# A change to a kernel

A Trainium2 kernel in raw Bass. Each change is traced through the code before it is run; then its result is given, and at the end why.

## The inputs

The reference program's inputs, by name, type and shape:

~~~text
x: float32 [6250, 256]
src: int32 [100000]
dst: int32 [100000]
edge_weight: float32 [100000]
L0_gnn_W: float32 [256, 256]
L0_gnn_b: float32 [256]
L0_mix_Wq: float32 [256, 256]
L0_mix_Wkv: float32 [512, 256]
L0_mix_Wproj: float32 [256, 256]
L0_mix_bproj: float32 [256]
L0_ffn_Wg: float32 [8, 256]
L0_ffn_bg: float32 [8]
L0_ffn_W1: float32 [8, 1024, 256]
L0_ffn_b1: float32 [8, 1024]
L0_ffn_W2: float32 [8, 256, 1024]
L0_ffn_b2: float32 [8, 256]
~~~

## The kernel

This version passes the check below. Parts that the changes do not touch are left out, as marked.

~~~python
import numpy as np
import concourse.bass as bass
from concourse import mybir
from contextlib import ExitStack
F32, F16, I32, U32, U16 = (mybir.dt.float32, mybir.dt.float16, mybir.dt.int32, mybir.dt.uint32, mybir.dt.uint16)
ALU = mybir.AluOpType
ACT = mybir.ActivationFunctionType
AX = mybir.AxisListType
P = 128
N, D = 6250, 256
NT = -(-N // P)
TAIL = N - (NT - 1) * P
NP = NT * P
E = 100000
EF = E // P
ER = E - EF * P
GT, NG = 28, 28
EC = GT * NG
RUN, SC, PC = 8, 32, 4
KG, RPT = SC // RUN, P // RUN
RUNS = (E + NG * NT * (RUN - 1)) // RUN
ETM = (RUNS + NT * (RPT - 1)) // RPT
UG, HG, OG, BG, LEAD = 12, 8, 4, 3, 6
GAIN = 6
ET = -(-ETM // (2 * UG)) * 2 * UG
assert EC > EF and GT * P + NT * (RUN - 1) <= SC * P
NE, H, TOP = 8, 1024, 2
MT = (TOP * N + NE * (P - 1)) // P
HB = H // P
DH = D // P
HEAD = 32
EPS = 1e-5
DEN_MIN = 1e-6
MISC = 3888
REC = 2440
CH = DH * NE * H // 1024
ROW = 2 * D + 2 * NE
class Arena:
    def __init__(self, t, cols):
        self.t, self.at, self.cols = t, 0, cols
    def take(self, n, dt=F32):
        words = n if dt in (F32, I32, U32) else -(-n // 2)
        words += words % 2
        a = self.t[:, self.at:self.at + words]
        self.at += words
        assert self.at <= self.cols, (self.at, self.cols)
        return (a if dt == F32 else a.bitcast(dt))[:, 0:n]
class Core:
    pass
def part_of(at, n):
    return slice(at, at + n) if isinstance(at, int) else bass.ds(at, n)
def matrix(a, n, m):
    return a.rearrange("p (n m) -> p n m", n=n, m=m)
class Chain:
    def __init__(self, e, sem):
        self.e, self.sem, self.n, self.k = e, sem, 0, 0
    def enter(self, i, per):
        self.before = self.n + self.k
        self.n, self.k, self.per = self.before + i * per, 0, per
    def leave(self, trips):
        assert self.k == self.per, (self.k, self.per)
        self.n, self.k = self.before + trips * self.per, 0
    def add(self, ins):
        self.k += 1
        ins.then_inc(self.sem, 1)
    def sync(self):
        self.e.wait_ge(self.sem, self.n + self.k)
    def link(self, ins):
        self.add(ins)
        self.sync()
def build(nc, A, out):
    ctx = ExitStack()
    with ctx:
        c = Core()
        c.sem = nc.alloc_semaphore
        sb = lambda name, n, dt=F32: ctx.enter_context(nc.sbuf_tensor(name, [P, n], dt))
        c.acc = sb("acc", NT * D)
        c.big = sb("big", 4 * 8192)
        c.rec = sb("rec", REC, I32)
        c.pos = sb("pos", ET, I32)
        c.misc = sb("misc", MISC)
        k = Arena(sb("consts", 656), 656)
        c.ident = k.take(P)
        c.ident16 = k.take(P, F16)
        c.before = k.take(P, F16)
        c.column = k.take(P)
        c.idx = [k.take(UG, I32) for _ in range(2)]
        c.valid = k.take(1)
        c.column16 = k.take(P, F16)
# ... lines 90 to 93 left out
        ps = ctx.enter_context(nc.psum_tensor("ps", [P, 8 * 512], F32))
        c.bank = [ps[:, 512 * i:512 * i + 512] for i in range(8)]
        c.wide = [ps[:, 1024 * i:1024 * i + 1024] for i in range(4)]
        wide16 = c.big[:, :].bitcast(F16)
# ... lines 98 to 101 left out
        dram = lambda name, shape, dt=F32: nc.dram_tensor(name, shape, dt).ap()
# ... lines 103 to 116 left out
    def __init__(self, j, u, more=True):
        self.j, self.u, self.i, self.more = j, u, j * 4 + u, more
        self.fresh = isinstance(j, int) and j == 0
    def next(self):
        return Turn(self.j + self.u // 3, (self.u + 1) % 4)
def fours(e, steps, body):
    assert steps % 4 == 0
    for u in range(4):
        body(Turn(0, u))
    with e.Fori(1, steps // 4 - 1) as j:
        for u in range(4):
            body(Turn(j, u))
    for u in range(4):
        body(Turn(steps // 4 - 1, u, u < 3))
def rank(nc, c, A):
# ... lines 132 to 159 left out
    masks = [ring.take(SC * GT, U16) for _ in range(2)]
    assert ring.at <= NT * EC // 2 and cleared < NT
    pairs = pieces.bitcast(I32)[:, :, :, 0]
    prod32 = [p.bitcast(I32) for p in prod]
# ... lines 164 to 170 left out
    most2, clamp, s_f, both = (big.take(4) for _ in range(4))
# ... lines 172 to 187 left out
    prefix = [c.wide[u] for u in (1, 2, 0)]
    firsts, begins, diffs = c.bank[4][:, 0:NG], c.bank[4][:, 64:65], c.bank[4][:, 128:128 + NG]
    sort_ps = [c.bank[u][:, 0:PC * SC] for u in range(2)]
    tr_ps = [c.bank[4 + u][:, 0:D] for u in range(2)]
    z_ps = [c.bank[6 + u][:, 0:D] for u in range(2)]
    dest_at = matrix(c.bank[6][:, 0:2 * NG * KG], NG * KG, 2)
    Z = NT // (NG // 4)
    SHARE = ((0, 1), (2, 3), (4, 5), (6,))
    def passed(e, sem, s, m):
        if not (s.fresh and m < 2):
            e.wait_ge(sem, s.j * Z + (m if m == 0 else m - 1))
    def stored(e, sems, s, m):
        if m >= 2:
            e.wait_ge(sems[m % 2], 64 * s.j + 16 * (m // 2) if m % 2 == 0 else 48 * s.j + 16 * (m // 2))
        elif not s.fresh:
            e.wait_ge(sems[m], 16 * (4 - m) * s.j)
    S = lambda name: c.sem("rank_" + name)
# ... lines 205 to 222 left out
    KR = SC * P // RUN
    with nc.Block(no_gpsimd_drain=True) as block:
# ... lines 225 to 244 left out
            def store(s):
                for m in SHARE[s.u]:
                    e.wait_ge(s_xt, s.j * Z + m + 1)
                    e.dma_start(c.xT_d[bass.ds((s.j * Z + m) * P, P), :].rearrange("p (h n) -> p h n", h=DH),
                                xT[m % 2]).then_inc(s_xs[m % 2], 16)
                for m in SHARE[s.u]:
                    e.wait_ge(s_zo, s.j * Z + m + 1)
                    e.dma_start(c.z_d[bass.ds((s.j * Z + m) * P, P), :], zo[m % 2]).then_inc(s_zs[m % 2], 16)
# ... lines 253 to 293 left out
            def indicate(n):
                if n >= 2:
                    e.wait_ge(s_dest, n - 1)
                e.tensor_scalar(ind[n % 2], kio, first_run[:, n:n + 1], None, ALU.is_ge).then_inc(s_ind, 1)
# ... lines 298 to 307 left out
            def scatter(s):
                e.wait_ge(s_what, s.i + 1)
                for n in range(KG):
                    k = s.i * KG + n
                    e.indirect_dma_start(out=c.rec_d, out_offset=bass.IndirectOffsetOnAxis(ap=to[:, k:k + 1], axis=0),
                                         in_=what[s.u][:, n * RUN * PC:(n + 1) * RUN * PC],
                                         in_offset=None).then_inc(s_sc[s.u], 16)
# ... lines 315 to 319 left out
        def _(e):
# ... lines 321 to 344 left out
            e.wait_ge(s_mt, 1)
            v.link(e.tensor_reduce(clamp[0:2, 0:1], c.bank[7][0:2, 0:P], AX.X, ALU.max))
            v.link(e.tensor_scalar(clamp[0:2, 0:1], clamp[0:2, 0:1], 2.0 ** -60, 2.0 ** 60, ALU.max, ALU.min))
            v.link(e.tensor_scalar(bits[0:2, 0:1], clamp[0:2, 0:1].bitcast(I32), 0x7F800000, None, ALU.bitwise_and))
# ... lines 349 to 352 left out
            e.wait_ge(s_mb, 1)
            v.add(e.tensor_copy(c.gscale, c.bank[7][:, 256:258]))
            v.link(e.tensor_copy(both, c.bank[7][:, 256:260]))
            e.tensor_tensor(c.gain, both[:, 2:3], both[:, 3:4], ALU.mult).then_inc(s_scale, 1)
            e.wait_ge(s_cnt, 1)
# ... lines 358 to 437 left out
            def column(s):
                across = lambda a: a.rearrange("p (n a) -> p n a", a=1)
                e.tensor_tensor(col_hot[s.u % 2], one(col_no).to_broadcast([P, GT, SC]),
                                across(col16[:, part_of(s.i * GT, GT)]).to_broadcast([P, GT, SC]), ALU.is_equal).then_inc(s_col, 1)
# ... lines 442 to 490 left out
            def norm(s, m):
                passed(e, s_tr, s, m)
                at = s.j * Z + m
                e.activation(xn[m % 2], c.acc3[:, part_of(at, 1), :], ACT.Identity, bias=c.nbias[:, part_of(at, 1)],
                             scale=c.rstd[:, part_of(at, 1)]).then_inc(s_xn, 1)
            def turned(s, m):
                e.wait_ge(s_tr, s.j * Z + m + 1)
                passed(e, s_z, s, m)
                stored(e, s_xs, s, m)
                e.copy(xT[m % 2], matrix(tr_ps[m % 2], DH, P)).then_inc(s_xt, 1)
            def high(s, m):
                e.wait_ge(s_z, s.j * Z + m + 1)
                stored(e, s_zs, s, m)
                e.activation(zo[m % 2][:, 0:D], z_ps[m % 2], ACT.Copy, scale=c.gscale[:, 1:2]).then_inc(s_zh, 1)
            for m in SHARE[0]:
                norm(Turn(0, 0), m)
            def mask(s):
                e.wait_ge(s_col, s.i + 1)
                if not (s.fresh and s.u < 2):
                    e.wait_ge(s_prod, s.i - 1)
                e.activation(matrix(masks[s.u % 2], GT, SC), col_hot[s.u % 2], ACT.Copy, scale=65535.0).then_inc(s_mask, 1)
# ... lines 512 to 514 left out
            def evict(s):
                e.wait_ge(s_sorted, s.i + 1)
                if not s.fresh:
                    e.wait_ge(s_sc[s.u], 16 * KG * s.j)
                e.copy(what[s.u].rearrange("p (c k) -> p c k", k=PC),
                       matrix(sort_ps[s.u % 2], PC, SC).rearrange("p k c -> p c k")).then_inc(s_what, 1)
            def sorting(s):
                for m in SHARE[s.u]:
                    turned(s, m)
                for m in SHARE[s.u]:
                    high(s, m)
                if s.more:
                    n = s.next()
                    for m in SHARE[n.u]:
                        norm(n, m)
                    mask(n)
                evict(s)
            fours(e, NG, sorting)
        @block.tensor
        def _(e):
# ... lines 535 to 546 left out
            e.wait_ge(s_max, 2)
            e.transpose(c.bank[7][0:2, 0:P], most2[:, 0:2], c.ident).then_inc(s_mt, 1)
            e.wait_ge(s_mr, 1)
            e.matmul(c.bank[7][:, 256:260], ones_row[0:2, :], both[0:2, :], start=True, stop=True).then_inc(s_mb, 1)
            e.wait_ge(s_runs, 1)
            e.matmul(firsts, before_f, fresh_runs, start=True, stop=True)
# ... lines 553 to 555 left out
            def turn(s, m):
                e.wait_ge(s_xn, s.j * Z + m + 1)
                passed(e, s_xt, s, m)
                for h in range(DH):
                    l = e.transpose(tr_ps[m % 2][:, h * P:h * P + P], xn[m % 2][:, h * P:h * P + P], c.ident)
                l.then_inc(s_tr, 1)
            def z(s, m):
                e.wait_ge(s_xt, s.j * Z + m + 1)
                passed(e, s_zo, s, m)
                for h in range(DH):
                    l = e.matmul(z_ps[m % 2], xT[m % 2][:, h, :], wz[:, h, :], start=h == 0, stop=h == DH - 1)
                l.then_inc(s_z, 1)
            def places(b):
                if b >= 3:
                    e.wait_ge(s_pos, b - 2)
                for x, y in cols:
                    e.matmul(prefix[b % 3][:, x:y], c.before, onehot[:, b, x:y], start=True, stop=False)
                for part in (lo16, hi16):
                    for x, y in cols:
                        l = e.matmul(prefix[b % 3][:, x:y], pick1[:, b, :], part[:, x:y], start=False, stop=part is hi16)
                l.then_inc(s_pre, 1)
            def reach(g):
                e.wait_ge(s_ind, g + 1)
                for n in range(KG):
                    l = e.matmul(dest_at[:, g * KG + n, :], ind[g % 2][:, n * P:n * P + P], dd16[:, g, :], start=True, stop=True)
                l.then_inc(s_dest, 1)
# ... lines 582 to 594 left out
            def gather(s):
                u = s.u % 2
                e.wait_ge(s_prod, s.i + 1)
                e.wait_ge(s_hots, s.i + 1)
                if not (s.fresh and s.u < 2):
                    e.wait_ge(s_what, s.i - 1)
                for n in range(GT):
                    l = e.matmul(matrix(sort_ps[u], PC, SC), slot_hot[u][:, :, n], prod[u][:, n, :, :],
                                 start=n == 0, stop=n == GT - 1)
                l.then_inc(s_sorted, 1)
            def sorting(s):
                for m in SHARE[s.u]:
                    turn(s, m)
                for m in SHARE[s.u]:
                    z(s, m)
                gather(s)
            fours(e, NG, sorting)
class Step:
    def __init__(self, j, u, more=True):
        self.j, self.u, self.more, self.i = j, u, more, j * 2 + u
        self.zero = isinstance(j, int) and j == u == 0
        self.fresh = isinstance(j, int) and j == 0
    def next(self):
        return Step(self.j + self.u, 1 - self.u)
    def later(self, n):
        return Step(self.j + n // 2, self.u, self.more)
    def prev(self):
        return Step(self.j - 1 + self.u, 1 - self.u)
def paired(e, steps, body, chain=None, per=0):
    assert steps % 2
    body(Step(0, 0))
    body(Step(0, 1))
    with e.Fori(1, steps // 2) as j:
        if chain:
            chain.enter(j - 1, 2 * per)
        for u in range(2):
            body(Step(j, u))
    if chain:
        chain.leave(steps // 2 - 1)
    body(Step(steps // 2, 0, False))
def edges(c):
    return matrix(c.rec[:, 0:2 * ET].bitcast(F16), ET, 4)
def collect(nc, c):
    misc = Arena(c.big, 32768)
    TR = -(-ET // P)
    loaded = [misc.take(P * PC, F16) for _ in range(TR)]
    q_i, dst_i = (misc.take(ET, I32) for _ in range(2))
    parts = [c.bank[k][:, :].bitcast(F16)[:, 0:ET] for k in range(PC)]
    S = lambda name: c.sem("collect_" + name)
    s_load, s_blk, s_tr, s_v, s_q, s_w = map(S, ("load", "blk", "tr", "vector", "q", "w"))
# ... lines 645 to 647 left out
        def _(e):
            for r in range(TR):
                k = min(P, ET - r * P)
                e.dma_start(loaded[r][0:k, :], c.rec_d[r * P * RPT:(r * P + k) * RPT, :].rearrange(
                    "(t s) w -> t (s w)", s=RPT)).then_inc(s_load, 16)
            e.dma_start(c.pos[0:1, :], c.blk_d).then_inc(s_blk, 16)
            e.wait_ge(s_blk, 16)
        @block.tensor
        def _(e):
            e.wait_ge(s_load, 16 * TR)
            for k in (1, 0, 2, 3):
                for r in range(TR):
                    n = min(P, ET - r * P)
                    l = e.transpose(parts[k][:, r * P:r * P + n], matrix(loaded[r], P, PC)[0:n, :, k], c.ident16[0:n, 0:n])
                l.then_inc(s_tr, 1)
        @block.scalar
        def _(e):
            e.wait_ge(s_tr, 1)
            e.copy(q_i, parts[1]).then_inc(s_q, 1)
            for k in (2, 3):
                e.wait_ge(s_tr, k + 1)
                e.copy(marks[:, :, k], parts[k]).then_inc(s_w, 1)
        @block.vector
        def _(e):
            v = Chain(e, s_v)
            e.wait_ge(s_q, 1)
            v.add(e.tensor_scalar(dst_i, q_i, 7, None, ALU.logical_shift_right))
            v.link(e.tensor_scalar(q_i, q_i, P - 1, None, ALU.bitwise_and))
            e.wait_ge(s_tr, 2)
            v.add(e.scalar_tensor_tensor(out=marks.bitcast(U16)[:, :, 0], in0=parts[0], scalar=4.0, in1=dst_i,
                                         op0=ALU.mult, op1=ALU.add))
            v.add(e.tensor_copy(marks[:, :, 1], q_i))
            e.wait_ge(s_w, 2)
            v.sync()
def graph(nc, c, A):
    misc, more = Arena(c.misc, MISC), Arena(c.rec, REC)
    more.t = c.rec[:, :].bitcast(F32)
    more.at = 2 * ET
    rows = [misc.take(2 * D, F16) for _ in range(UG)]
    near = [matrix(misc.take(UG * 3), UG, 3) for _ in range(2)]
    hot = [matrix((misc if k < 5 else more).take(2 * P, F16), 2, P) for k in range(HG)]
    same = [(more if k else misc).take(P, F16) for k in range(OG)]
    marks = edges(c)
    CW, CN = 512, 32
    big = Arena(c.big, CN * CW)
    raw1 = c.big[:, CN * CW:2 * CN * CW]
    staged = [raw1[:, (CN - 4 + u) * CW:(CN - 3 + u) * CW] for u in range(4)]
    staged_last = [c.rec[:, u * CW:(u + 1) * CW].bitcast(F32) for u in (0, 1, 2, 0)]
    raw2 = [big.take(CW) for _ in range(4)]
    wq, wk, wv, wp = (matrix(big.take(DH * D), DH, D) for _ in range(4))
    xT = [matrix(big.take(D), DH, P) for _ in range(4)]
    turned = [big.take(D) for _ in range(2)]
    ex = [big.take(D) for _ in range(2)]
    kf, qf = [big.take(D) for _ in range(2)], [matrix(big.take(D), DH, P) for _ in range(2)]
    vo = [matrix(big.take(DH * (P + 1)), DH, P + 1) for _ in range(2)]
    sums = matrix(big.take(DH * (P + 4)), DH, P + 4)
    heads, head = big.take(P), big.take(4)
    den, a = big.take(NE), big.take(D)
    aT = matrix(big.take(D), DH, P)
    bias, added, ones, zeros = big.take(D), big.take(D), big.take(P), big.take(D + 4)
    most, biases = big.take(2 * CN), big.take(NE * HB)
    most2, clamp, s_f, both = (big.take(4) for _ in range(4))
    bits = big.take(2, I32)
    flat = {k: A[k].rearrange("p a b -> p (a b)") for k in ("w1T", "w2T")}
    turns, LOOPS, B0, L0, L1 = ET // UG, ET // (2 * UG), 13, 27, 32
    tiles_of = lambda at: min(2 * UG, ETM - at * 2 * UG)
    assert UG < tiles_of(LOOPS - 1)
    M2, M9, LAST = 8, 16, 25
    assert 4 * B0 >= NT + 3 and 4 * (L0 - B0) >= NT + 5 and L1 + 5 <= LOOPS and 24 * L1 >= 3 * CW // 2
    out_ps = [c.bank[k][:, 0:D] for k in range(BG)]
    ctx_ps, tr_ps = matrix(c.bank[3][:, 0:DH * (P + 1)], DH, P + 1), c.bank[3][:, 0:D]
    k_ps, q_ps = [c.bank[4 + u][:, 0:D] for u in range(2)], [matrix(c.bank[4 + u][:, 0:D], DH, P) for u in range(2)]
    v_ps, pj_ps = c.bank[6][:, 0:D], c.bank[7][:, 0:D]
    nd_ps = matrix(c.bank[6][:, 0:DH * (P + 4)], DH, P + 4)
    most_ps, bias_ps = c.bank[5], c.bank[7][:, 0:D]
    S = lambda name: c.sem("graph_" + name)
    s_near, s_idx, s_g, s_same, s_hot = map(S, ("near", "idx", "gpsimd", "same", "hot"))
    s_row, s_mm, s_add = ([S(f"{name}{k}") for k in range(UG)] for name in ("row", "mm", "add"))
    s_w, s_w2, s_ones, s_v, s_b1, s_bias, s_added = map(S, ("weights", "weights2", "ones", "vector", "b1", "bias", "added"))
    s_x = [S(f"x{k}") for k in range(4)]
    s_k, s_kr, s_ke, s_kf, s_vz, s_vo, s_vend, s_ctx, s_bd = map(S, (
        "k", "k_relu", "k_exp", "kf", "vz", "vo", "vend", "ctx", "sums"))
    s_q, s_qr, s_qe, s_qf = map(S, ("q", "q_relu", "q_exp", "qf"))
    s_nd, s_den, s_inv, s_at, s_tr, s_aT, s_pj, s_mix = map(S, ("nd", "den", "inverse", "at", "tr", "aT", "pj", "mix"))
    s_raw1, s_raw2, s_red = [S(f"raw1_{k}") for k in range(4)], [S(f"raw2_{k}") for k in range(4)], S("reduced")
    s_staged, s_last = [S(f"staged{k}") for k in range(4)], [S(f"last{k}") for k in range(3)]
    s_bmax, s_mt, s_mr, s_mb, s_scale, s_hi, s_lo = map(S, ("most", "most_t", "most_r", "most_b", "scale", "hi", "lo"))
    idx = c.idx
    first = lambda q: isinstance(q, int) and q == 0
    def live(s):
        return not isinstance(s, int) or 0 <= s < NT
    def wait(e, sem, n):
        if not (isinstance(n, int) and n <= 0):
            e.wait_ge(sem, n)
    def loops(e, body):
        for at, end in ((0, 1), (1, M2), (M2, B0 - 1), (B0 - 1, B0), (B0, B0 + 1), (B0 + 1, M9), (M9, LAST), (LAST, LAST + 1),
                        (LAST + 1, L0), (L0, L0 + 4), (L0 + 4, L1), (L1, L1 + 3), (L1 + 3, L1 + 4), (L1 + 4, LOOPS - 1),
                        (LOOPS - 1, LOOPS)):
            if end - at == 1:
                body(at, at)
            else:
                with e.Fori(at, end) as j:
                    body(j, at)
    def weight(layer, n, m):
        if layer == 0:
            return c.w1[n][:, part_of(m * CW, CW)]
        return c.w2_parts[:, part_of(m * (CW // D), CW // D), n, :]
    def unsplit(layer, at, h, u, m):
        if layer == 0:
            return raw1[:, part_of(m * CW, CW)]
        n = 2 * h + u
        return matrix(staged_last[n - 4] if at == L1 + 3 and n >= 4 else staged[n % 4], CW // D, D)
    with nc.Block(no_gpsimd_drain=True) as block:
        @block.sync
        def _(e):
            e.dma_start(wk, A["kv_wT"][:, :, 0:D]).then_inc(s_w, 16)
            e.dma_start(wv, A["kv_wT"][:, :, D:2 * D]).then_inc(s_w, 16)
            e.dma_start(bias[0:1, :], A["proj_b"]).then_inc(s_w, 16)
            e.dma_start(bias[1:2, :], A["gnn_b"]).then_inc(s_w, 16)
            def block_of_x(s, u):
                e.dma_start(xT[u], c.xT_d[part_of(s * P, P), :].rearrange("p (h n) -> p h n", h=DH)).then_inc(s_x[u], 16)
            def w1_chunk(m, u, free):
                if free:
                    e.wait_ge(s_red, m - 3)
                e.dma_start(raw1[:, part_of(m * CW, CW)], flat["w1T"][:, part_of(m * CW, CW)]).then_inc(s_raw1[u], 16)
            def w2_chunk(m, u):
                e.wait_ge(s_red, CN + m - 3)
                e.dma_start(raw2[u], flat["w2T"][:, part_of(m * CW, CW)]).then_inc(s_raw2[u], 16)
            for u in range(4):
# ... lines 777 to 810 left out
            def stage(m, to, sem):
                e.dma_start(to, flat["w2T"][:, part_of(m * CW, CW)]).then_inc(sem, 16)
# ... lines 813 to 820 left out
            for u in range(4):
                if u == 3:
                    e.wait_ge(s_lo, 2 * CN - 3)
                stage(CN - 4 + u, staged_last[u], s_last[u % 3])
        def gather(e, q, u, tiles=UG):
            for k in range(tiles):
                if k == 0:
                    e.wait_ge(s_idx, q + 1)
                if not first(q):
                    e.wait_ge(s_mm[k], q)
                e.indirect_dma_start(out=rows[k], out_offset=None, in_=c.z_d,
                                     in_offset=bass.IndirectOffsetOnAxis(ap=idx[u][:, k:k + 1], axis=0)).then_inc(s_row[k], 16)
        @block.gpsimd
        def _(e):
            for q in range(turns - 1):
                gather(e, q, q % 2)
            gather(e, turns - 1, 1, tiles_of(LOOPS - 1) - UG)
        @block.scalar
        def _(e):
            def fetch(q, u):
                if not first(q) and not (isinstance(q, int) and q == 1):
                    e.wait_ge(s_mm[UG - 1], q - 1)
                e.copy(idx[u], marks.bitcast(U16)[:, part_of(q * UG, UG), 0]).then_inc(s_idx, 1)
                e.copy(near[u], marks[:, part_of(q * UG, UG), 1:4]).then_inc(s_near, 1)
            def weigh(j, t):
                n = j * (2 * UG) + t
                wait(e, s_same, n + 1)
                k, q = (t - HG) % UG, j * 2 + (t - HG) // UG
                wait(e, s_mm[k], q + 1)
                for half in range(2):
                    e.activation(hot[t % HG][:, half, :], same[t % OG], ACT.Copy,
                                 scale=near[t // UG][:, t % UG, 1 + half:2 + half]).then_inc(s_hot, 1)
            def features(h, k, s):
                u = 1 - h % 2
# ... lines 855 to 857 left out
                if k == 3 and live(s - 1):
                    e.wait_ge(s_kr, s)
                    wait(e, s_kf, s - 2)
                    e.activation(ex[u], turned[u], ACT.Exp, scale=-1.0).then_inc(s_ke, 1)
                if k == 4 and live(s - 1):
                    o = vo[u]
                    e.wait_ge(s_vz, s)
                    wait(e, s_ctx, s - 2)
                    if isinstance(s, int) and s == NT:
                        for m in range(DH):
# ... lines 868 to 871 left out
            def attention(h, k, b):
# ... lines 873 to 884 left out
                if k == 4 and live(b - 3):
                    e.wait_ge(s_tr, b - 2)
                    wait(e, s_pj, b - 3)
                    e.copy(aT, matrix(tr_ps, DH, P)).then_inc(s_aT, 1)
            def weights(j, at, h, k, layer, base):
# ... lines 890 to 903 left out
            def turn(j, at):
                for t in range(tiles_of(at)):
                    h, k = t // 6, t % 6
                    if at < B0:
# ... lines 908 to 912 left out
                    elif L1 <= at < L1 + 4:
                        weights(j, at, h, k, 1, L1)
                    if t % UG == 6:
                        if t // UG == 0:
                            fetch(j * 2 + 1, 1)
                        elif at < LOOPS - 1:
                            fetch(j * 2 + 2, 0)
                    weigh(j, t)
# ... lines 921 to 923 left out
        def compare(e, j, t):
            wait(e, s_hot, 2 * (j * (2 * UG) + t - OG + 1))
            e.tensor_scalar(same[t % OG], c.column16, near[t // UG % 2][:, t % UG, 0:1], None, ALU.is_equal).then_inc(s_same, 1)
        @block.vector
        def _(e):
# ... lines 929 to 938 left out
            def features(h, k, s):
                u = 1 - h % 2
                if k == 3 and live(s - 1):
                    e.wait_ge(s_ke, s)
                    wait(e, s_ctx, s - 2)
                    e.scalar_tensor_tensor(out=kf[u], in0=k_ps[u], scalar=1.0, in1=ex[u],
                                           op0=ALU.add, op1=ALU.max).then_inc(s_kf, 1)
# ... lines 946 to 952 left out
            def attention(h, k, b):
                u = 1 - h % 2
                if k == 3 and live(b - 1):
                    e.wait_ge(s_qe, b)
                    wait(e, s_nd, b - 2)
                    e.scalar_tensor_tensor(out=qf[u], in0=q_ps[u], scalar=1.0, in1=matrix(ex[u], DH, P),
                                           op0=ALU.add, op1=ALU.max).then_inc(s_qf, 1)
                if k == 1 and live(b - 2):
                    e.wait_ge(s_nd, b - 1)
                    wait(e, s_tr, b - 2)
                    e.tensor_scalar(matrix(den, DH, 4), nd_ps[:, :, P:P + 4], DEN_MIN, None, ALU.max).then_inc(s_den, 1)
                    e.wait_ge(s_den, b - 1)
# ... lines 965 to 970 left out
            def add_bias(s):
                rows_of = c.acc3[:, part_of(s, 1), :]
                if isinstance(s, int) and s == 0:
                    e.wait_ge(s_bias, 2)
                e.tensor_tensor(rows_of, rows_of, added.rearrange("p (a d) -> p a d", a=1), ALU.add).then_inc(s_added, 1)
                e.wait_ge(s_added, s + 1)
            def add_mix(b):
                e.wait_ge(s_pj, b + 1)
                rows_of = c.acc3[:, part_of(b, 1), :]
                e.tensor_tensor(rows_of, rows_of, pj_ps.rearrange("p (a d) -> p a d", a=1), ALU.add).then_inc(s_mix, 1)
                e.wait_ge(s_mix, b + 1)
            def most_of(j, at, h, k):
                if k == 4:
                    m = j * 4 + h
                    if at < M2:
                        e.wait_ge(s_raw1[h], 16 * (j + 1))
                        part = raw1[:, part_of(m * CW, CW)]
                    else:
                        e.wait_ge(s_raw2[h], 16 * (j - M2 + 1))
                        part = raw2[h]
                    e.tensor_reduce(most[:, part_of(m, 1)], part, AX.X, ALU.max, apply_absolute_value=True).then_inc(s_red, 1)
# ... lines 992 to 995 left out
                    v.add(e.tensor_reduce(most2[:, 0:1], most[:, 0:CN], AX.X, ALU.max))
                    v.add(e.tensor_reduce(most2[:, 1:2], most[:, CN:2 * CN], AX.X, ALU.max))
                    v.link(e.tensor_reduce(clamp[:, 2:3], biases, AX.X, ALU.max, apply_absolute_value=True))
                    e.tensor_tensor(most2[:, 0:1], most2[:, 0:1], clamp[:, 2:3], ALU.max).then_inc(s_bmax, 1)
                if k == 5 and h == 2:
                    e.wait_ge(s_mt, 1)
                    v.link(e.tensor_reduce(clamp[0:2, 0:1], most_ps[0:2, 0:P], AX.X, ALU.max))
                    v.link(e.tensor_scalar(clamp[0:2, 0:1], clamp[0:2, 0:1], 2.0 ** -60, 2.0 ** 60, ALU.max, ALU.min))
                    v.link(e.tensor_scalar(bits[0:2, 0:1], clamp[0:2, 0:1].bitcast(I32), 0x7F800000, None, ALU.bitwise_and))
                    v.add(e.tensor_scalar(s_f[0:2, 0:1].bitcast(I32), bits[0:2, 0:1], -1.0, 257.0 * 2 ** 23, ALU.mult, ALU.add))
                    v.link(e.tensor_scalar(s_f[0:2, 1:2].bitcast(I32), bits[0:2, 0:1], 3.0 * 2 ** 23, None, ALU.subtract))
                    v.add(e.tensor_scalar(both[0:2, 0:2], c.ident[0:2, 0:2], s_f[0:2, 0:1], None, ALU.mult))
                    e.tensor_scalar(both[0:2, 2:4], c.ident[0:2, 0:2], s_f[0:2, 1:2], None, ALU.mult).then_inc(s_mr, 1)
                if k == 5 and h == 3:
                    e.wait_ge(s_mb, 1)
                    v.link(e.tensor_copy(c.scale, most_ps[:, 256:258]))
                    v.link(e.tensor_copy(c.descale, most_ps[:, 258:260]))
                    v.link(e.tensor_tensor(c.descale[:, 1:2], c.descale[:, 0:1], c.descale[:, 1:2], ALU.mult))
                    e.nop().then_inc(s_scale, 1)
            def weights(j, at, h, k, layer, base):
                if k in (2, 5):
                    u = k // 5
                    m = (j - base) * 8 + 2 * h + u
                    e.wait_ge(s_hi, m + 1 + CN * layer)
                    e.scalar_tensor_tensor(out=weight(layer, 1, m), in0=unsplit(layer, at, h, u, m), scalar=c.scale[:, layer:layer + 1],
                                           in1=weight(layer, 0, m), op0=ALU.mult, op1=ALU.subtract).then_inc(s_lo, 1)
            def turn(j, at):
                _, starts = nc.values_load_multi_w_load_instructions(
                    c.pos[0:1, part_of(j * (2 * UG), 2 * UG)], engines=[mybir.EngineType.DVE], min_val=0, max_val=(NT - 1) * D,
                    skip_runtime_bounds_check_because="a count of at most NT - 1 ends, times D")
                for t in range(tiles_of(at)):
                    q, k, n = j * 2 + t // UG, t % UG, t + LEAD
                    h, x = t // 6, t % 6
                    s, b = j * 4 + h, (j - B0) * 4 + h
                    if n == UG or n == 2 * UG and at < LOOPS - 1:
                        e.wait_ge(s_near, j * 2 + n // UG + 1)
                    if n < tiles_of(at) or at < LOOPS - 1:
                        compare(e, j, n)
                    if at < B0:
                        features(h, x, s)
                    elif at < L0:
                        attention(h, x, b)
                        if at == LAST:
                            scales(h, x)
                    elif at < L0 + 4:
                        weights(j, at, h, x, 0, L0)
                    elif L1 <= at < L1 + 4:
                        weights(j, at, h, x, 1, L1)
                    if at < M9:
                        most_of(j, at, h, x)
                    rows_of = c.acc[:, bass.ds(starts[t], D)]
                    if k:
                        e.wait_ge(s_add[k - 1], q + 1)
                    elif not first(q):
                        e.wait_ge(s_add[UG - 1], q)
                    if at < B0 and x == 5 and live(s):
                        add_bias(s)
                    if B0 <= at < L0 and x == 0 and live(b - 4):
                        add_mix(b - 4)
                    e.wait_ge(s_mm[k], q + 1)
                    e.scalar_tensor_tensor(out=rows_of, in0=out_ps[t % BG], scalar=c.gain, in1=rows_of,
                                           op0=ALU.mult, op1=ALU.add).then_inc(s_add[k], 1)
            e.wait_ge(s_bias, 1)
            e.tensor_copy(added, bias_ps).then_inc(s_bias, 1)
            e.wait_ge(s_near, 1)
            for n in range(LEAD):
                compare(e, 0, n)
            loops(e, turn)
        @block.tensor
        def _(e):
            def features(j, h, k, s):
                if k == 0 and live(s - 2):
                    e.wait_ge(s_kf, s - 1)
                    e.wait_ge(s_vo, s - 1)
                    for m in range(DH):
                        l = e.matmul(ctx_ps[:, m, :], kf[h % 2][:, m * P:m * P + P], vo[h % 2][:, m, :], start=False, stop=False)
                    l.then_inc(s_ctx, 1)
                    if isinstance(s, int) and s - 2 == NT - 1:
                        e.matmul(ctx_ps, zeros[:, 0:P], matrix(zeros[:, 0:DH * (P + 1)], DH, P + 1), start=False, stop=True).then_inc(s_ctx, 1)
                if k == 1 and live(s):
                    e.wait_ge(s_x[h], 16 * (j + 1))
                    wait(e, s_kf, s - 1)
                    for x in range(DH):
                        l = e.matmul(k_ps[h % 2], xT[h][:, x, :], wk[:, x, :], start=x == 0, stop=x == 1)
                    l.then_inc(s_k, 1)
                if k == 3 and live(s):
                    wait(e, s_vo, s)
                    for x in range(DH):
                        l = e.matmul(v_ps, xT[h][:, x, :], wv[:, x, :], start=x == 0, stop=x == 1)
                    l.then_inc(s_vz, 1)
            def attention(j, h, k, b):
                if k == 0 and live(b - 2):
                    if isinstance(b, int) and b == 2:
                        e.wait_ge(s_bd, 1)
                    e.wait_ge(s_qf, b - 1)
                    wait(e, s_at, b - 2)
                    for m in range(DH):
                        l = e.matmul(nd_ps[:, m, :], qf[h % 2][:, m, :], sums[:, m, :], start=True, stop=True)
                    l.then_inc(s_nd, 1)
                if k == 1 and live(b):
                    e.wait_ge(s_x[h], 16 * (j - B0 + NT // 4 + (2 if h == 0 else 1)))
                    if isinstance(b, int) and b == 0:
                        e.wait_ge(s_w2, 32)
                    if isinstance(b, int) and b < 2:
                        e.wait_ge(s_kf, NT)
                    else:
                        e.wait_ge(s_qf, b - 1)
                    for m in range(DH):
                        for x in range(DH):
                            l = e.matmul(q_ps[h % 2][:, m, :], wq[:, x, m * P:m * P + P], xT[h][:, x, :], start=x == 0, stop=x == 1)
                    l.then_inc(s_q, 1)
                if k == 3 and live(b - 2):
                    e.wait_ge(s_at, b - 1)
                    wait(e, s_aT, b - 2)
                    for m in range(DH):
                        l = e.transpose(tr_ps[:, m * P:m * P + P], a[:, m * P:m * P + P], c.ident)
                    l.then_inc(s_tr, 1)
                if k == 5 and live(b - 3):
                    e.wait_ge(s_aT, b - 2)
                    wait(e, s_mix, b - 3)
                    for m in range(DH):
                        l = e.matmul(pj_ps, aT[:, m, :], wp[:, m, :], start=m == 0, stop=m == DH - 1)
                    l.then_inc(s_pj, 1)
            def scales(h, k):
                if k == 3 and h == 2:
                    e.wait_ge(s_bmax, 1)
                    e.transpose(most_ps[0:2, 0:P], most2[:, 0:2], c.ident).then_inc(s_mt, 1)
                if k == 3 and h == 3:
                    e.wait_ge(s_mr, 1)
                    e.matmul(most_ps[:, 256:260], ones[0:2, :], both[0:2, :], start=True, stop=True).then_inc(s_mb, 1)
            def product(j, t):
                q, k = j * 2 + t // UG, t % UG
                e.wait_ge(s_hot, 2 * (j * 2 * UG + t + 1))
                e.wait_ge(s_row[k], 16 * (q + 1))
                wait(e, s_add[(k - BG) % UG], j * 2 + (t - BG) // UG + 1)
                o, w = out_ps[t % BG], hot[t % HG]
                e.matmul(o, w[:, 0, :], rows[k][:, 0:D], start=True, stop=False)
                e.matmul(o, w[:, 0, :], rows[k][:, D:2 * D], start=False, stop=False)
                e.matmul(o, w[:, 1, :], rows[k][:, 0:D], start=False, stop=True).then_inc(s_mm[k], 1)
            def turn(j, at):
                for t in range(tiles_of(at)):
                    h = t // 6
                    if at < B0:
                        features(j, h, t % 6, j * 4 + h)
                    elif at < L0:
                        attention(j, h, t % 6, (j - B0) * 4 + h)
                        if at == LAST:
                            scales(h, t % 6)
                    product(j, t)
            e.wait_ge(s_ones, 4)
            e.wait_ge(s_w, 16 * 4)
            e.matmul(bias_ps, ones[0:2, :], bias[0:2, :], start=True, stop=True).then_inc(s_bias, 1)
            e.matmul(ctx_ps, zeros[:, 0:P], matrix(zeros[:, 0:DH * (P + 1)], DH, P + 1), start=True, stop=False)
            loops(e, turn)
def route(nc, c, A):
    misc, more, pos = Arena(c.misc, MISC), Arena(c.rec, REC), Arena(c.pos, ET)
    more.t = c.rec[:, :].bitcast(F32)
    pos.t = c.pos[:, :].bitcast(F32)
    c.prob = [pos.take(NT) for _ in range(TOP)]
    c.slot = [pos.take(NT, I32) for _ in range(TOP)]
    c.expert = pos.take(MT, I32)
    c.token = pos.take(MT, I32)
    c.share = matrix(more.take(NT * NE), NT, NE)
    st = matrix(more.take(NT * 6), NT, 6)
    mean, var, std, rstd = (more.take(NT) for _ in range(4))
    scores = matrix(more.take(NT * NE), NT, NE)
    shared = more.at
    wg = matrix(more.take(DH * NE), DH, NE)
    wg16 = matrix(more.take(DH * 2 * NE, F16), DH, 2 * NE)
    bg, ones = more.take(NE), more.take(P)
    XB, TB, GB, LIFT = 3, 4, 7, 2048.0
    xn = [misc.take(D) for _ in range(XB)]
    xT = [matrix(misc.take(2 * D, F16), 2 * DH, P) for _ in range(2)]
    tok = [misc.take(ROW, F16) for _ in range(TB)]
    S = lambda name: c.sem("route_" + name)
    s_blank, s_acc, s_dump = map(S, ("blank", "acc", "dump"))
    s_w, s_v, s_var, s_std, s_ones, s_xn, s_tr, s_xt, s_gate, s_hi, s_lo = map(S, (
        "weights", "vector", "var", "std", "ones", "xn", "tr", "xt", "gate", "hi", "lo"))
    s_score, s_half, s_wh, s_wl = S("score"), S("half"), S("gate_hi"), S("gate_lo")
    s_st = [S(f"store{k}") for k in range(TB)]
    tr_ps = [matrix(c.bank[4 + u][:, 0:D].bitcast(F16), 2 * DH, P) for u in range(2)]
    g_ps = [matrix(c.bank[u][:, 0:GB * 2 * NE], GB, 2 * NE) for u in range(2)]
    bg_ps = c.bank[2][:, 0:NE]
    with nc.Block(no_gpsimd_drain=True) as block:
        @block.sync
        def _(e):
            e.dma_start(wg, A["gate_wT"]).then_inc(s_w, 16)
            e.dma_start(bg[0:1, :], A["gate_b"]).then_inc(s_w, 16)
            e.wait_ge(s_blank, TB)
            for i in range(NT):
                rows = P if i < NT - 1 else TAIL
                e.dma_start(c.out[i * P:i * P + rows, :], c.acc[0:rows, i * D:i * D + D]).then_inc(s_acc, 16)
                e.wait_ge(s_lo, i + 1)
                e.dma_start(c.tok_d[i * P:i * P + P, :], tok[i % TB].bitcast(F32)).then_inc(s_st[i % TB], 16)
# ... lines 1190 to 1200 left out
            def measure(i):
                v.add(e.bn_stats(st[:, i:i + 1, :], c.acc3[:, i:i + 1, :]))
            def settle(g):
                part = slice(g * GB, g * GB + GB)
                m, x, q = mean[:, part], var[:, part], st[:, part, :]
                v.sync()
                v.add(e.tensor_tensor(m, q[:, :, 1], q[:, :, 4], ALU.add))
                v.link(e.tensor_tensor(x, q[:, :, 1], q[:, :, 4], ALU.subtract))
                v.add(e.tensor_tensor(q[:, :, 0], q[:, :, 2], q[:, :, 5], ALU.add))
                v.link(e.tensor_tensor(x, x, x, ALU.mult))
                v.add(e.tensor_scalar(m, m, 0.5, None, ALU.mult))
                v.link(e.tensor_scalar(x, x, 0.25, EPS, ALU.mult, ALU.add))
                e.scalar_tensor_tensor(out=x, in0=q[:, :, 0], scalar=1.0 / D, in1=x, op0=ALU.mult, op1=ALU.add).then_inc(s_var, 1)
            def invert(g):
                part = slice(g * GB, g * GB + GB)
                e.wait_ge(s_std, g + 1)
                v.link(e.reciprocal(rstd[:, part], std[:, part]))
            def norm(i):
                if i >= XB:
                    e.wait_ge(s_lo, i - XB + 1)
                e.tensor_scalar(xn[i % XB], c.acc3[:, i:i + 1, :], mean[:, i:i + 1], rstd[:, i:i + 1],
                                ALU.subtract, ALU.mult).then_inc(s_xn, 1)
            def score(g):
                e.wait_ge(s_gate, g * GB + GB)
                e.tensor_scalar(scores[:, g * GB:g * GB + GB, :], g_ps[g % 2][:, :, NE:2 * NE], 1.0 / LIFT, None,
                                ALU.mult).then_inc(s_half, 1)
                e.wait_ge(s_half, g + 1)
                e.tensor_tensor(scores[:, g * GB:g * GB + GB, :], g_ps[g % 2][:, :, 0:NE], scores[:, g * GB:g * GB + GB, :],
                                ALU.add).then_inc(s_score, 1)
# ... lines 1230 to 1247 left out
        def _(e):
            for i in range(NT):
                e.wait_ge(s_hi, i + 1)
                e.tensor_tensor(tok[i % TB][:, D:2 * D], xn[i % XB], tok[i % TB][:, 0:D], ALU.subtract).then_inc(s_lo, 1)
        @block.scalar
        def _(e):
            def deviation(g):
                e.wait_ge(s_var, g + 1)
                e.activation(std[:, g * GB:g * GB + GB], var[:, g * GB:g * GB + GB], ACT.Sqrt).then_inc(s_std, 1)
            def high(i):
                e.wait_ge(s_xn, i + 1)
                if i >= TB:
                    e.wait_ge(s_st[i % TB], 16 * (i // TB))
                    e.wait_ge(s_tr, i - TB + 1)
                e.copy(tok[i % TB][:, 0:D], xn[i % XB]).then_inc(s_hi, 1)
            def turned_copy(i):
                e.wait_ge(s_tr, i + 1)
                if i >= 2:
                    e.wait_ge(s_gate, i - 1)
                e.copy(xT[i % 2], tr_ps[i % 2]).then_inc(s_xt, 1)
# ... lines 1268 to 1279 left out
            def turn(i):
                e.wait_ge(s_lo, i + 1)
                if i >= 2:
                    e.wait_ge(s_xt, i - 1)
                for h in range(2 * DH):
                    l = e.transpose(tr_ps[i % 2][:, h, :], tok[i % TB][:, h * P:h * P + P], c.ident16)
                l.then_inc(s_tr, 1)
            def gate(i):
                g, n = i // GB, i % GB
                e.wait_ge(s_xt, i + 1)
                if n == 0 and g >= 2:
                    e.wait_ge(s_score, g - 1)
                o = g_ps[g % 2][:, n, :]
                for h in range(DH):
                    e.matmul(o, xT[i % 2][:, h, :], wg16[:, h, :], start=h == 0, stop=False)
                for h in range(DH):
                    l = e.matmul(o[:, 0:NE], xT[i % 2][:, DH + h, :], wg16[:, h, 0:NE], start=False, stop=h == DH - 1)
                l.then_inc(s_gate, 1)
# ... lines 1298 to 1312 left out
    slots, after = matrix(misc.take(NE * NT), NE, NT), matrix(misc.take(NE * NT), NE, NT)
# ... lines 1314 to 1323 left out
    lead = more.take(NT)
    above, sums = matrix(c.bank[0][:, 0:NE * NT], NE, NT), matrix(c.bank[1][:, 0:NE * NT], NE, NT)
    flat = lambda a: a.rearrange("p a b -> p (a b)")
    turned = lambda a: a.rearrange("p a b -> p b a")
# ... lines 1328 to 1332 left out
        def _(e):
            e.wait_ge(s_share, 1)
            e.dma_start(c.tok_d[0:NP, D:ROW // 2].rearrange("(t p) w -> p t w", p=P),
                        share).then_inc(s_stored, 16)
# ... lines 1337 to 1389 left out
        def _(e):
            e.wait_ge(s_gap, 1)
            e.activation(ex, gap, ACT.Exp).then_inc(s_ex, 1)
        @block.tensor
        def _(e):
            e.wait_ge(s_mask, 1)
            e.wait_ge(s_c, 1)
            e.matmul(flat(above), c.before, flat(mask16), start=True, stop=True)
            e.matmul(flat(sums), ones16, flat(mask16), start=True, stop=True).then_inc(s_cnt, 1)
# ... lines 1399 to 1405 left out
    hot_tile = [matrix(misc.take(7 * MT), 7, MT) for _ in range(2)]
    who = c.bank[2][:, 0:MT]
    some = lambda a, g: a[:, part_of(g, 1), :].rearrange("p a (t b) -> p (a t) b", b=1)
    s_n, s_rows, s_tiles = map(S, ("number", "rows", "tiles"))
# ... lines 1410 to 1413 left out
        def _(e):
            e.wait_ge(s_stored, 16)
# ... lines 1416 to 1422 left out
            def numbers(g):
                for k in range(TOP):
                    e.wait_ge(s_tiles, g * TOP + k + 1)
                    e.tensor_tensor(hot_tile[k], hot_tile[k], some(matrix(number, NT // 7, 7), g).to_broadcast([P, 7, MT]),
                                    ALU.mult).then_inc(s_number, 1)
# ... lines 1428 to 1440 left out
            def hots(g, first=False):
                for k in range(TOP):
                    if not first:
                        e.wait_ge(s_used[k], g)
                    e.tensor_tensor(hot_tile[k], c.column[:, 0:MT].rearrange("p (a t) -> p a t", a=1).to_broadcast([P, 7, MT]),
                                    some(tile_f[k], g).to_broadcast([P, 7, MT]), ALU.is_equal).then_inc(s_tiles, 1)
                    e.tensor_tensor(hot_row[k], c.column.rearrange("p (a t) -> p a t", a=1).to_broadcast([P, 7, P]),
                                    some(row_f[k], g).to_broadcast([P, 7, P]), ALU.is_equal).then_inc(s_rows, 1)
# ... lines 1449 to 1460 left out
            def sums(g, start=False, stop=False):
                for k in range(TOP):
                    e.wait_ge(s_rows, g * TOP + k + 1)
                    e.wait_ge(s_number, g * TOP + k + 1)
                    for n in range(7):
                        l = e.matmul(who, hot_row[k][:, n, :], hot_tile[k][:, n, :], start=start and k == n == 0,
                                     stop=stop and k == TOP - 1 and n == 6)
                    l.then_inc(s_used[k], 1)
# ... lines 1469 to 1472 left out
def experts(nc, c, A):
# ... lines 1474 to 1485 left out
    S = lambda name: c.sem("experts_" + name)
    s_b, s_bias, s_bx, s_tr, s_xt, s_h, s_relu, s_high, s_low, s_out, s_y2, s_y = map(S, (
        "b1", "bias", "b1_x", "tr", "xt", "h", "relu", "high", "low", "out", "y2", "y"))
    AHEAD, LAG = 6, HB + HB // 2
    s_xs, s_ys, s_t, s_p, s_wt, s_b2 = [S("xs0"), S("xs1")], [S("ystore0"), S("ystore1")], S("sum"), S("shares"), S("weight"), S("b2")
    tr_ps = [matrix(c.bank[u][:, 0:D].bitcast(F16), 2 * DH, P) for u in range(2)]
    h_ps = [matrix(c.wide[1 + u], HB, P) for u in range(2)]
    y_ps = [c.bank[6], c.bank[7]]
    half = HB // 2
    w1h, w1l = c.w1
    KNOWN = 8
    def known(e, kind, i):
        _, x = nc.values_load_multi_w_load_instructions(
            c.expert[0:1, i:min(i + KNOWN, MT)], engines=[kind], min_val=0, max_val=NE - 1,
            skip_runtime_bounds_check_because="a count of at most NE - 1 ends")
        return x
    def turn(e, i):
        u = i % 2
        e.wait_ge(s_xs[u], 16 * (i // 2 + 1))
        if i >= 2:
            e.wait_ge(s_xt, i - 1)
        for n in range(2 * DH):
            l = e.transpose(tr_ps[u][:, n, :], xs[u][:, n * P:n * P + P], c.ident16)
        l.then_inc(s_tr, 1)
# ... lines 1510 to 1552 left out
    def result(e, i):
        u = i % 2
        e.wait_ge(s_t, i + 1)
        if i >= 2:
            e.wait_ge(s_ys[u], 16 * (i // 2))
        e.activation(y[u], y2[u], ACT.Copy, scale=weight[i % 4]).then_inc(s_y, 1)
    def total(e, i, x):
        u = i % 2
        e.wait_ge(s_out, i + 1)
        if i >= 2:
            e.wait_ge(s_y, i - 1)
        e.scalar_tensor_tensor(out=y2[u], in0=y_ps[u][:, D:2 * D], scalar=c.descale[:, 1:2], in1=b2[:, bass.ds(x * D, D)],
                               op0=ALU.mult, op1=ALU.add).then_inc(s_y2, 1)
        e.wait_ge(s_y2, i + 1)
        e.scalar_tensor_tensor(out=y2[u], in0=y_ps[u][:, 0:D], scalar=c.descale[:, 1:2], in1=y2[u],
                               op0=ALU.mult, op1=ALU.add).then_inc(s_t, 1)
    with nc.Block(no_gpsimd_drain=True) as block:
        @block.sync
        def _(e):
            e.dma_start(b1, A["b1T"]).then_inc(s_b, 16)
            e.dma_start(b2, A["b2"].rearrange("(a e) d -> a (e d)", a=1).to_broadcast([P, NE * D])).then_inc(s_b2, 16)
            e.wait_ge(s_b2, 16)
        @block.gpsimd
        def _(e):
            def gather(s):
                if not s.fresh:
                    e.wait_ge(s_tr, s.i - 1)
                    e.wait_ge(s_p, s.i - 1)
                e.indirect_dma_start(out=xs[s.u].bitcast(F32), out_offset=None, in_=c.tok_d,
                                     in_offset=bass.IndirectOffsetOnAxis(ap=c.token[:, s.i:s.i + 1], axis=0)).then_inc(s_xs[s.u], 16)
            def scatter(s):
                e.wait_ge(s_y, s.i + 1)
                if not s.zero:
                    e.wait_ge(s_ys[1 - s.u], 16 * (s.j + s.u))
                e.indirect_dma_start(out=c.out, out_offset=bass.IndirectOffsetOnAxis(ap=c.token[:, s.i:s.i + 1], axis=0),
                                     in_=y[s.u], in_offset=None, compute_op=ALU.add,
                                     bounds_check=N - 1, oob_is_err=False).then_inc(s_ys[s.u], 16)
# ... lines 1590 to 1602 left out
            def step(i):
                u = i % 2
                e.wait_ge(s_tr, i + 1)
                if i >= 2:
                    e.wait_ge(s_h, 2 * i - 2)
                e.copy(xT[u], tr_ps[u]).then_inc(s_xt, 1)
                e.copy(shares[u], xs[u][:, 2 * D:ROW].bitcast(F32)).then_inc(s_p, 1)
# ... lines 1610 to 1622 left out
            def split(i, n):
                u = i % 2
                e.wait_ge(s_relu, 2 * i + 1 + n)
                if i >= 2 and n == 0:
                    e.wait_ge(s_out, i - 1)
                part = slice(n * half, (n + 1) * half)
                e.tensor_copy(high[u][:, part, :], hidden[:, part, :]).then_inc(s_high, 1)
                e.wait_ge(s_high, 2 * i + 1 + n)
                e.tensor_tensor(low[u][:, part, :], hidden[:, part, :], high[u][:, part, :], ALU.subtract).then_inc(s_low, 1)
# ... lines 1632 to 1657 left out
_INS = ["x", "src", "dst", "edge_weight", "gnn_wT", "gnn_b", "q_wT", "kv_wT", "proj_wT", "proj_b",
        "gate_wT", "gate_b", "w1T", "b1T", "w2T", "b2"]
def kernel(**inputs):
# ... lines 1661 to 1677 left out
    for name in _INS:
        arrays["in_" + name] = _np.ascontiguousarray(lay[name])
        args[name] = nc.dram_tensor("in_" + name, lay[name].shape, _mybir.dt.from_np(lay[name].dtype),
                                    kind="ExternalInput").ap()
    out = nc.dram_tensor("out0", (N, D), F32, kind="ExternalOutput").ap()
# ... lines 1683 to 1685 left out
~~~

## The check

Each version is built for the chip and then run in the instruction-level simulator with its race detector on. The run must end, and the outputs must be finite and agree with the reference within bounds. A version can fail by a data race, a semaphore race, a deadlock, NaN or inf, wrong values, a read of memory that it has not written, or a refusal by the build. The simulator fills memory that was never written with NaN and refuses most reads of bytes that still belong to an earlier tile. The race detector takes semaphore waits and drains, with what follows from them, as order. Queue order serves between TensorE's matmuls and transposes, except in the row-tile case below; on another engine it does not order a compute instruction's write after an earlier compute instruction's read, whatever the distance. It also counts as data races, when nothing orders them, two engines on one PSUM bank and 32-partition quadrant, reads included; two matmuls from different row tiles of one tiling mode into one bank and quadrant; and two Pool instructions in which different Q7 cores both read or both write the same 16 partitions, the cores being counted from each operand's start partition. A wait on an engine's compute instruction covers its earlier compute instructions. Most reads of SBUF or PSUM bytes last written under another tensor's name are refused, padding included.

## Change 1, to the kernel above

~~~diff
--- before.py
+++ after.py
@@ -20,7 +20,7 @@
 KG, RPT = SC // RUN, P // RUN
 RUNS = (E + NG * NT * (RUN - 1)) // RUN
 ETM = (RUNS + NT * (RPT - 1)) // RPT
-UG, HG, OG, BG, LEAD = 12, 8, 4, 3, 6
+UG, HG, OG, BG, LEAD = 12, 8, 4, 6, 6
 GAIN = 6
 ET = -(-ETM // (2 * UG)) * 2 * UG
 assert EC > EF and GT * P + NT * (RUN - 1) <= SC * P
@@ -711,10 +711,10 @@
     flat = {k: A[k].rearrange("p a b -> p (a b)") for k in ("w1T", "w2T")}
     turns, LOOPS, B0, L0, L1 = ET // UG, ET // (2 * UG), 13, 27, 32
     tiles_of = lambda at: min(2 * UG, ETM - at * 2 * UG)
-    assert UG < tiles_of(LOOPS - 1)
+    assert UG < tiles_of(LOOPS - 1) and ETM % 2 == 0
     M2, M9, LAST = 8, 16, 25
     assert 4 * B0 >= NT + 3 and 4 * (L0 - B0) >= NT + 5 and L1 + 5 <= LOOPS and 24 * L1 >= 3 * CW // 2
-    out_ps = [c.bank[k][:, 0:D] for k in range(BG)]
+    out_ps = [c.bank[k // 2][:, k % 2 * D:k % 2 * D + D] for k in range(BG)]
     ctx_ps, tr_ps = matrix(c.bank[3][:, 0:DH * (P + 1)], DH, P + 1), c.bank[3][:, 0:D]
     k_ps, q_ps = [c.bank[4 + u][:, 0:D] for u in range(2)], [matrix(c.bank[4 + u][:, 0:D], DH, P) for u in range(2)]
     v_ps, pj_ps = c.bank[6][:, 0:D], c.bank[7][:, 0:D]
@@ -1052,7 +1052,8 @@
                         add_bias(s)
                     if B0 <= at < L0 and x == 0 and live(b - 4):
                         add_mix(b - 4)
-                    e.wait_ge(s_mm[k], q + 1)
+                    if t % 2 == 0:
+                        e.wait_ge(s_mm[k + 1], q + 1)
                     e.scalar_tensor_tensor(out=rows_of, in0=out_ps[t % BG], scalar=c.gain, in1=rows_of,
                                            op0=ALU.mult, op1=ALU.add).then_inc(s_add[k], 1)
             e.wait_ge(s_bias, 1)
@@ -1127,7 +1128,8 @@
                 q, k = j * 2 + t // UG, t % UG
                 e.wait_ge(s_hot, 2 * (j * 2 * UG + t + 1))
                 e.wait_ge(s_row[k], 16 * (q + 1))
-                wait(e, s_add[(k - BG) % UG], j * 2 + (t - BG) // UG + 1)
+                if t % 2 == 0:
+                    wait(e, s_add[(k - BG + 1) % UG], j * 2 + (t - BG + 1) // UG + 1)
                 o, w = out_ps[t % BG], hot[t % HG]
                 e.matmul(o, w[:, 0, :], rows[k][:, 0:D], start=True, stop=False)
                 e.matmul(o, w[:, 0, :], rows[k][:, D:2 * D], start=False, stop=False)
~~~

### Trace

1. Hunks in order.
 - `BG` goes from 3 to 6.
 - The assert gains `ETM % 2 == 0`.
 - `out_ps` becomes six 256-column halves of banks 0 to 2.
 - On vector, `wait_ge(s_mm[k], q + 1)` becomes, on even `t` only, a wait on `s_mm[k + 1]`.
 - On tensor, `product` waits on `s_add[(k - BG + 1) % UG]` on even `t` only.

2. Constants. `RUNS` = (100000 + 28·49·7)//8 = 13700. `ETM` = (13700 + 735)//16 = 902, which is even. `ET` = 912, `LOOPS` = 38, and the last turn has 902 − 888 = 14 tiles, above 12. The assert holds. Since 24 % 6 = 0, slot `t % BG` stays consistent across turns, so pairs (0,1), (2,3), (4,5) own banks 0, 1, 2.

3. Space and neighbours. Slot 5 is bank 2, columns 256:512. `ctx_ps`/`tr_ps` use bank 3; k and q use 4 and 5, v and nd use 6, pj and bias use 7. Nothing printed in graph shares banks 0 to 2. Each matmul output is 256 fp32, inside one bank.

4. Does `start=True` of tile t+1 spoil tile t in the same bank? The Trainium skill's PSUM page says it clears bits of the whole bank, not data. Tile t's third matmul (`stop=True`) precedes it, and matmuls complete in program order, so no open group loses its sum. Tile t's data stay readable.

5. Tensor reuse wait.
 - j=0, t=0, 2, 4: value 0 + (−5, −3, −1)//12 + 1 = 0, so skipped; the banks are fresh.
 - t=6: `s_add[1]` ≥ 1, which is tile 1, the second half of bank 0.
 - j=5, t=0: `s_add[7]` ≥ 10, which is t=19 of turn 4, slot 1.
 - j=5, t=4: `s_add[11]` ≥ 10, slot 5.
 - j=37, t=12: `s_add[7]` ≥ 75, which is t=7.
 Each names the last reader of the bank about to be written. Odd t writes that same bank after it. The earlier add is covered because it is earlier on vector, and vector also waits on it.

6. Can vector read a bank while tensor writes it? At t=0 it waits `s_mm[1]` ≥ q+1, so both halves are finished before either is read. t=1 has no mm wait and reads the second half, already covered. Tensor returns to bank 0 at t=6, after add 1. Bank and quadrant stay apart in time. Index `k + 1` peaks at 11; in the last turn t=12 waits `s_mm[1]`, and t=13 exists.

7. The even wait pulls tensor's tile t+1 ahead of vector's add t. Is there a cycle through the ring? `product(t+1)` has no add wait, and t needs add t−5, already issued. Its hot tile: vector's compare at t makes tile t+6 and waits for hot tiles through t+2, so scalar has already passed t+1. In the last turn, where later compares vanish, `same[13]` comes from t=7 and weigh 13 needs product 5. Gather for t+1 needs the product twelve tiles earlier and `s_idx` from a past fetch. No cycle.

8. Tensor side jobs sit before `product(t+1)`, at odd x.
 - Features x=1 needs `s_kf` ≥ s−1, from vector's previous step x=3.
 - x=3 needs `s_vo` ≥ s; scalar's x=4 body waits `s_vz` ≥ s and `s_ctx`, both earlier tensor work.
 - Attention x=1 needs `s_qf` ≥ b−1, from the previous step.
 - x=5 needs `s_aT` from scalar x=4, and `s_mix` ≥ b−3 from `add_mix(b-4)` at x=0. Those made by vector all precede its blocked position.

9. Attention x=3 needs `s_at` ≥ b−1 while vector may be blocked at x=2. The den step is at k=1 and continues with `wait_ge(s_den, b - 1)`; the lines that increment `s_at` are left out, so their k is not shown. If it were k=3 this would hang; the printed lines do not show that.

10. Scales: tensor at h=2, x=3 (t=15) needs `s_bmax`, while vector at t=14 waits for product 15. The condition guarding `s_bmax` is left out. `s_mr` is made at t=17 and needed at t=21, which closes. `s_mt` is made at tensor t=15 and needed at vector t=17.

11. Accumulator order: `rows_of` may repeat between neighbours. Waits on `s_add[k - 1]` and `s_add[UG - 1]` remain, so read-modify-writes stay serial, as do `add_bias` and `add_mix`. `s_mm` increments all come from tensor and `s_add` from vector, monotone, so no semaphore race appears.

12. Weighing: the riskiest new access is vector reading `out_ps` at odd t with no wait of its own; `e.wait_ge(s_mm[k + 1], q + 1)` at the even tile closes it. The remaining risk is a hang through the unseen positions of `s_at` or `s_bmax`. The forecast is a pass.

Verdict before the run: it passes the check (chance of passing: 86 in 100).

### Result

The version passed the check. It also gave the right result on a Trainium2 chip.

## Why change 1 passed

A near version failed with a data race:

~~~text
PsumBankConflict: PSUM bank conflict (core 0): DVE READ(ps) and the earlier PE WRITE(ps) both use PSUM bank 0, partitions 0-31, and nothing orders them: the earlier instruction is PE instruction #1537 and engine DVE is only synchronized with PE instructions through #1532.
Prior Instruction I-15643 :  PE Matmult out=[dt.float32@ps_set+256:[[4096, 128], [1, 256]]] in=[dt.float16@misc_set+512:[[7776, 128], [1, 256]], dt.float16@misc_set+6672:[[7776, 128], [1, 128]]] start_tensor_calc=False stop_tensor_calc=True tile_size=(128, 128) tile_position=(0, 0)  update:S[graph_mm1]++1
[cut]
~~~

From that version to this one:

~~~diff
--- before.py
+++ after.py
@@ -712,5 +712,5 @@
     turns, LOOPS, B0, L0, L1 = ET // UG, ET // (2 * UG), 13, 27, 32
     tiles_of = lambda at: min(2 * UG, ETM - at * 2 * UG)
-    assert UG < tiles_of(LOOPS - 1)
+    assert UG < tiles_of(LOOPS - 1) and ETM % 2 == 0
     M2, M9, LAST = 8, 16, 25
     assert 4 * B0 >= NT + 3 and 4 * (L0 - B0) >= NT + 5 and L1 + 5 <= LOOPS and 24 * L1 >= 3 * CW // 2
@@ -1053,5 +1053,6 @@
                     if B0 <= at < L0 and x == 0 and live(b - 4):
                         add_mix(b - 4)
-                    e.wait_ge(s_mm[k], q + 1)
+                    if t % 2 == 0:
+                        e.wait_ge(s_mm[k + 1], q + 1)
                     e.scalar_tensor_tensor(out=rows_of, in0=out_ps[t % BG], scalar=c.gain, in1=rows_of,
                                            op0=ALU.mult, op1=ALU.add).then_inc(s_add[k], 1)
@@ -1128,5 +1129,6 @@
                 e.wait_ge(s_hot, 2 * (j * 2 * UG + t + 1))
                 e.wait_ge(s_row[k], 16 * (q + 1))
-                wait(e, s_add[(k - BG) % UG], j * 2 + (t - BG) // UG + 1)
+                if t % 2 == 0:
+                    wait(e, s_add[(k - BG + 1) % UG], j * 2 + (t - BG + 1) // UG + 1)
                 o, w = out_ps[t % BG], hot[t % HG]
                 e.matmul(o, w[:, 0, :], rows[k][:, 0:D], start=True, stop=False)
~~~

`BG = 6` puts two tiles' results in one bank: tiles t and t+1 (t even) hold columns 0:256 and 256:512. Vector could therefore read one half while tensor writes the other.

The near version has this layout but waits per tile, `e.wait_ge(s_mm[k], q + 1)`. Its message names a DVE read of bank 0 and the earlier PE write at `ps_set+256`, which updates `graph_mm1`. That write is the second half. The read is likely the add of an even tile on the first half, released by `s_mm[0]` only. Different columns do not help. The check's text and the Trainium skill's PSUM page both make bank and 32-partition quadrant the unit, reads included.

Here `e.wait_ge(s_mm[k + 1], q + 1)` on even t holds the read until both halves are written. The reverse direction is kept by the tensor wait on `s_add[(k - BG + 1) % UG]`. Tile 6 waits for the add of tile 1, the last reader of bank 0. The old form waited for tile 0 only, which leaves the read of tile 1 open against the write of tile 6 (no message shown for that pair).

The later vector wait closes no cycle: `product(t+1)` has no add wait, and `product(t)` needs the add of t−5. `ETM` is 902, so every even tile has a partner.

The trace in hindsight. The forecast was right. Step 6 decided it, with step 5 for the reverse direction. 

Recounted: `ETM` 902, 14 tiles in the last turn, `s_add[7]` ≥ 10 at j=5, t=0, and ≥ 75 at j=37, t=12.

Steps 9 and 10 left open where `s_at` and `s_bmax` are incremented. The run ended, so neither blocks. Step 8 relied on unprinted lines for who increments `s_vo`, and did not mention scalar's x=3 `e.wait_ge(s_kr, s)`, whose producer is also unprinted; the pass settles both.

To carry over. When two tiles' results are packed into one PSUM bank and 32-partition quadrant, and the second write does not wait for the first read, check that the reader waits for the last write of the pair and the writer for the last read of the pair. Then check that the producer of the second tile needs nothing that the delayed reader has yet to do.
